# Widening matmul moved to a full 128-row selector and cleared span buffer, with SBUF freed by merging scratch tensors

A Trainium2 kernel in raw Bass, reviewed for correctness before it was run.

## The reference

~~~python
import numpy as np
import jax
import jax.numpy as jnp
def _softmax(x, axis=-1):
    return jax.nn.softmax(x, axis=axis)
def _gelu(x):
    return jax.nn.gelu(x, approximate=True)
def _silu(x):
    return jax.nn.silu(x)
def _sigmoid(x):
    return jax.nn.sigmoid(x)
def _layernorm(x, axis=-1, eps=1e-05):
    m = jnp.mean(x, axis=axis, keepdims=True)
    v = jnp.var(x, axis=axis, keepdims=True)
    return (x - m) / jnp.sqrt(v + eps)
def _scatter_add(tgt, idx, src, axis=0):
    return tgt.at[idx].add(src)
def _segment_sum(src, seg, n):
    return jax.ops.segment_sum(src, seg, n)
kernel_name = 'mk_cond_resid_d1_seqx_r2_9e0c90'
def setup_inputs(seed: int=0):
    np.random.seed(seed)
    _w = jnp.asarray
    def _rec_inputs():
        import jax
        import jax.numpy as jnp
        _rk = jax.random.key(seed)
        x = -0.0003929 + 0.9999 * jax.random.normal(jax.random.fold_in(_rk, 1), (2, 2048, 512), jnp.float32)
        _lenS = 2048 - jax.random.randint(jax.random.fold_in(_rk, 7), (2,), 0, max(1, 2048 // 4) + 1, jnp.int32)
        _lenS2 = 2048 - jax.random.randint(jax.random.fold_in(_rk, 8), (2,), 0, max(1, 2048 // 4) + 1, jnp.int32)
        cond_2048 = 0.00782532 + 1.00527 * jax.random.normal(jax.random.fold_in(_rk, 11), (2, 1024), jnp.float32)
        return (x, cond_2048)
    x, cond_2048 = _rec_inputs()
    def _L0_cond_setup():
        import jax, jax.numpy as jnp
        import numpy as np
        B, S, D_MODEL, D_INNER, D_STATE = (4, 2048, 512, 1024, 16)
        key = jax.random.key(seed)
        ks = jax.random.split(key, 12)
        inp = {'x': jax.random.normal(ks[0], (B, S, D_MODEL), jnp.float32), 't_emb': jax.random.normal(ks[1], (B, D_INNER), jnp.float32), 'W_in': jax.random.normal(ks[2], (2 * D_INNER, D_MODEL), jnp.float32) * 0.02, 'W_conv': jax.random.normal(ks[3], (D_INNER, 1, 4), jnp.float32) * 0.1, 'b_conv': jnp.zeros((D_INNER,), jnp.float32), 'ln_g': jnp.ones((D_INNER,), jnp.float32), 'ln_b': jnp.zeros((D_INNER,), jnp.float32), 'W_xproj': jax.random.normal(ks[4], (3 * D_STATE, D_INNER), jnp.float32) * 0.02, 'W_dt': jax.random.normal(ks[5], (D_STATE, D_STATE), jnp.float32) * 0.01, 'b_dt': jax.random.uniform(ks[6], (D_STATE,), jnp.float32) * 0.1, 'A_log': jax.random.normal(ks[7], (D_STATE,), jnp.float32) * 0.1, 'D': jnp.ones((D_INNER,), jnp.float32) * 0.1, 'W_out': jax.random.normal(ks[8], (D_MODEL, D_INNER), jnp.float32) * 0.02}
        return inp
    _L0_cond_all = _L0_cond_setup()
    _L0_cond_in = {k: v for k, v in _L0_cond_all.items() if k in ('W_in', 'W_conv', 'b_conv', 'ln_g', 'ln_b', 'W_xproj', 'W_dt', 'b_dt', 'A_log', 'D', 'W_out')}
    del _L0_cond_all
    return {'x': x, 'cond_2048': cond_2048, 'L0_cond_W_in': _L0_cond_in['W_in'], 'L0_cond_W_conv': _L0_cond_in['W_conv'], 'L0_cond_b_conv': _L0_cond_in['b_conv'], 'L0_cond_ln_g': _L0_cond_in['ln_g'], 'L0_cond_ln_b': _L0_cond_in['ln_b'], 'L0_cond_W_xproj': _L0_cond_in['W_xproj'], 'L0_cond_W_dt': _L0_cond_in['W_dt'], 'L0_cond_b_dt': _L0_cond_in['b_dt'], 'L0_cond_A_log': _L0_cond_in['A_log'], 'L0_cond_D': _L0_cond_in['D'], 'L0_cond_W_out': _L0_cond_in['W_out']}
def reference(x, cond_2048, L0_cond_W_in, L0_cond_W_conv, L0_cond_b_conv, L0_cond_ln_g, L0_cond_ln_b, L0_cond_W_xproj, L0_cond_W_dt, L0_cond_b_dt, L0_cond_A_log, L0_cond_D, L0_cond_W_out):
    import jax
    import jax.numpy as jnp
    def _L0_cond_ref(x, t_emb, W_in, W_conv, b_conv, ln_g, ln_b, W_xproj, W_dt, b_dt, A_log, D, W_out):
        import jax, jax.numpy as jnp
        import numpy as np
        B, S, D_MODEL, D_INNER, D_STATE = (4, 2048, 512, 1024, 16)
        d_inner = W_conv.shape[0]
        d_state = A_log.shape[0]
        xr, gate = jnp.split(x @ W_in.T, 2, axis=-1)
        xr = xr + t_emb[:, None, :]
        xc = jax.lax.conv_general_dilated(xr.transpose(0, 2, 1), W_conv, (1,), [(3, 0)], feature_group_count=d_inner, dimension_numbers=('NCH', 'OIH', 'NCH')) + b_conv[None, :, None]
        xc = jax.nn.silu(xc).transpose(0, 2, 1)
        mu = xc.mean(-1, keepdims=True)
        var = xc.var(-1, keepdims=True)
        xn = (xc - mu) / jnp.sqrt(var + 1e-05) * ln_g + ln_b
        Bm, Cm, dt = jnp.split(xn @ W_xproj.T, 3, axis=-1)
        dt = jnp.tanh(dt @ W_dt.T + b_dt) * 0.01
        A = -jnp.tanh(A_log)
        Ad = 1.0 + dt * A
        Bd = Bm * jnp.minimum(jnp.linalg.norm(xn, axis=-1, keepdims=True), 1.0)
        h0 = jnp.zeros((xn.shape[0], d_state, d_inner), xn.dtype)
        def step(h, inputs):
            ad, bd, xt, ct = inputs
            h = jnp.clip(h * ad[:, :, None] + bd[:, :, None] * xt[:, None, :], -10.0, 10.0)
            yt = jnp.einsum('bd,bdh->bh', ct, h)
            return (h, yt)
        _, ys = jax.lax.scan(step, h0, (Ad.transpose(1, 0, 2), Bd.transpose(1, 0, 2), xn.transpose(1, 0, 2), Cm.transpose(1, 0, 2)))
        y = ys.transpose(1, 0, 2) + D * xn
        return y * jax.nn.silu(gate) @ W_out.T
    x = x + _L0_cond_ref(x, cond_2048, L0_cond_W_in, L0_cond_W_conv, L0_cond_b_conv, L0_cond_ln_g, L0_cond_ln_b, L0_cond_W_xproj, L0_cond_W_dt, L0_cond_b_dt, L0_cond_A_log, L0_cond_D, L0_cond_W_out)
    return x
_drawn_inputs = setup_inputs
def setup_inputs(seed=0):
    import zlib
    import numpy as np
    out = dict(_drawn_inputs(seed))
    spreads = {'L0_cond_b_conv': (0.0, 0.1),
     'L0_cond_ln_g': (1.0, 0.2),
     'L0_cond_ln_b': (0.0, 0.1),
     'L0_cond_D': (0.10000000149011612, 0.6)}
    factors = {'L0_cond_W_dt': 8.0, 'L0_cond_b_dt': 8.0, 'L0_cond_A_log': 8.0}
    for name, (base, spread) in spreads.items():
        noise = np.random.default_rng([zlib.crc32(name.encode()), seed]).standard_normal(out[name].shape)
        drawn = base * np.exp(spread * noise) if base else spread * noise
        out[name] = jnp.asarray(drawn.astype(out[name].dtype))
    for name, factor in factors.items():
        out[name] = (out[name] * factor).astype(out[name].dtype)
    return out
~~~

## The kernel before

This version passed the check below.

Parts that the change does not touch are left out, as marked.

~~~python
import numpy as np
import concourse.bass as bass
from concourse import mybir
from contextlib import ExitStack
BATCH, SEQ, DM, DI, NS, TAPS = 2, 2048, 512, 1024, 16, 4
P = 128
DB = DI // P
CB = DM // P
STEPS = BATCH * SEQ // P
SUB = 32
NSUB = P // SUB
NQ = 4
QN = NS // NQ
TILES = DB * NQ
BANK = 512
CLIP = 10.0
WS = 64.0
EPS = 1e-5
RING = 4
AHEAD = 2
LAG = 4
HOLD = 4
def shape_constants():
# ... lines 24 to 27 left out
    sub = np.tile(sub, (NSUB, 1))
    heads = np.array([P - 1] + [SUB * jj for jj in range(1, NSUB)])
    prefix = ((s[:, None] <= heads[None, :]) & (s[:, None] >= 1)).astype(np.float32)
    low = np.where((s % SUB) >= NS, -1.0, 0.0).astype(np.float32)[:, None]
    c128 = np.concatenate([np.eye(P, dtype=np.float32), tri, sub, prefix, -prefix, low], axis=1)
    carry = np.zeros((2, NS, NSUB, NS, SUB), np.float16)
    for n in range(NS):
        carry[:, n, 1:, n, :] = 1.0
        carry[:, n, 0, n, 0] = 1.0
    ones = np.ones((1, NSUB * DI), np.float16)
    return {"c128": c128, "carry": carry.reshape(2 * NS, -1), "ones16": ones}
SEMS = """
xT_in xT_high xT_low diag_set w_piece0 w_piece1 w_piece2 w_piece3 w_high w_low
res_in out_done0 out_done1 const_in fixed_in
xstack_in0 xstack_in1 stack_in0 stack_in1 bound_out bound_in0 bound_in1
gw_ready sums_ready sums_taken halo_set prep prepared act_prep
filled low_copied bounded scanned weighed flipped
xr_ready xr_taken xt_ready xt_taken z_ready z_taken zT_ready zT_taken dt_ready dt_taken
mb_ready mb_taken nb_ready nb_taken carry_ready carry_taken lend_set
hend_ready hend_taken yT_ready yT_taken gate_ready gate_taken
out_ready out_taken
conv_ready halo_saved conv_taken stats aggr rstd moments z1 zb ad scan_p recip weighted bound16 bound_all
norm_in xa xg xn_done xh_done xl_done yT_high squares root nrm nb16 tt_done xd_done xd_used kend_done c_out c_in
y_gated h1_done carry16
h0_ready h0_taken h1_in0 h1_in1 decay0 h1_high h1_low
""".split()
def build(nc, A, out, scratch, r_dram, c_dram):
    F, H = mybir.dt.float32, mybir.dt.float16
    ALU, ACT = mybir.AluOpType, mybir.ActivationFunctionType
    with ExitStack() as S:
        def sb(name, shape, dt=F):
            return S.enter_context(nc.sbuf_tensor(name, shape, dt))
        sem = {n: S.enter_context(nc.semaphore(n)) for n in SEMS}
        w_in = sb("w_in", [P, 2, CB, 2 * DI], H)
        w_out = sb("w_out", [P, 2, DB, DM], H)
        c128 = sb("c128_sb", [P, 2 * P + SUB + 2 * NSUB + 1])
# ... lines 64 to 69 left out
        cols = sb("cols_sb", [P, DB, 3 + TAPS + BATCH])
        small = sb("small_sb", [NS, 3 * NS + 2])
        row_g = sb("row_g", [P, DI])
        row_b = sb("row_b", [P, DI])
        row_d = sb("row_d", [P, DI])
        gw = sb("gw", [P, DB, 3 * NS])
        sums = sb("sums", [P, 2, 3 * NS])
        conv_b = sb("conv_b", [P, BATCH, DB])
        a01 = sb("a01", [NS, 2])
        halfs = sb("halfs", [P, 2])
        unit = sb("unit", [NS, 1])
        idle = sb("idle", [P, 2])
        zeros = sb("zeros", [NS, P])
        xf = sb("xf", [P, CB, P])
        x16 = sb("x16", [P, 2, 2, CB, P], H)
        xr = sb("xr", [P, BATCH, DB, TAPS - 1 + P])
        diag = sb("diag", [P, TAPS, DB, P])
        yT = sb("yT", [P, 2, DB, P], H)
        xc = sb("xc", [P, DI])
        ws = sb("ws", [P, 5, DB])
        xn = sb("xn", [P, 2, DI])
        wx, bw = (xn[:, i, 0:3 * NS * DB].rearrange("p (c m) -> p c m", c=DB) for i in range(2))
        xh = sb("xh", [P, DI], H)
        xl = sb("xl", [P, DI], H)
        st = sb("st", [P, 2, 6])
        mom = sb("mom", [P, 2])
        tiny = sb("tiny", [P, 8])
        z = sb("z", [P, 3 * NS])
        z1 = sb("z1", [P, 3 * NS])
        zT = sb("zT", [NS, 3, P])
        th = sb("th", [NS, P])
        ad = sb("ad", [NS, P])
        first_decay = sb("first_decay", [NS, 1])
        pf = sb("pf", [NS, 2, P])
        p_end = sb("p_end", [NS, 2])
        bc = sb("bc", [NS, 2, 2, P])
        bnd16 = sb("bnd16", [NS, 2, 2, P], H)
        mT = sb("mT", [P, 2, P])
        nbh = sb("nbh", [P, NS], H)
        nbl = sb("nbl", [P, NS], H)
        bqm = sb("bqm", [P, 2, NSUB, 2, NS], H)
        tth = sb("tth", [P, NS, SUB], H)
        ttl = sb("ttl", [P, NS, SUB], H)
        h1 = sb("h1", [NS, DI])
        pack = sb("pack", [SUB + 2, 2, DI])
        lend = pack[0:NS]
        spans = pack[SUB:SUB + 2].rearrange("h q d -> h (q d)").bitcast(H).rearrange("h (q c) -> h q c", q=2)
        one2 = sb("one2", [SUB + 2, P], H)[SUB:SUB + 2]
        h16 = yT[0:NS].rearrange("n h c t -> n h (c t)")
        ch = xh
        cc = xl
        xs = sb("xs", [P, 2, NSUB, DI], H)
        ts = sb("ts", [P, 2, NSUB, NS * SUB], H)
        low = sb("low", [P, RING, BANK])
        ks = sb("ks", [P, 2, NS, P])
        kend = sb("kend", [P, 2, DB, NS])
        crep = sb("crep", [P, 2, NS, P])
        prod = sb("prod", [P, HOLD, QN, P])
        gate = sb("gate", [P, DI])
        ones = gate[:, 0:P]
        xd = xc
        res = sb("res", [P, DM])
        ps_fill = S.enter_context(nc.psum_tensor("ps_fill", [P, RING, BANK], F))
        ps_y = S.enter_context(nc.psum_tensor("ps_y", [P, 2, BANK], F))
        ps_job = S.enter_context(nc.psum_tensor("ps_job", [P, 2, BANK], F))
        def since(eng, name, value):
            if isinstance(value, int) and value <= 0:
                return
            eng.wait_ge(sem[name], value)
        JOBS = [(0, 2, "z", 0, 1, 1), (3, 1, "yT", 0, -1, 2),
# ... lines 140 to 150 left out
        LAST = {(name, i): first + parts - 1 for first, parts, name, i, _, _ in JOBS}
        Z_AT = 24
        GATED_AT = (2 * (TILES // 2 - 1 + LAG) + 2, 2 * (LAG - 1) + 2)
        BANK_OF = {(name, i): m % 2 for m, (_, _, name, i, _, _) in enumerate(JOBS)}
# ... lines 155 to 179 left out
        STAGED = len(staged)
# ... lines 181 to 189 left out
        N_CONST = 16 * 4
        N_FIXED = 16 * 9
        N_XSTACK = 16 * 3 * NSUB
        N_STACK = 16 * (3 * NSUB + NSUB - 1)
        N_BOUND = 16 * 3
# ... lines 195 to 202 left out
        def _(sp):
# ... lines 204 to 213 left out
            def later_loads():
# ... lines 215 to 224 left out
                for n in range(STAGED, len(pieces)):
                    sp.wait_ge(sem["w_high"], n - STAGED + 1)
                    sp.wait_ge(sem["w_low"], n - STAGED + 1)
                    load_piece(n)
            def body(k, p):
# ... lines 230 to 233 left out
                if exists(k, 2):
                    b, c = chunk(2)
                    since(sp, "xT_high", k + 2)
                    since(sp, "xT_low", k + 2)
                    sp.dma_start(xf[:], xT_dram[b, :, :, bass.ds(c * P, P)]).then_inc(sem["xT_in"], 16)
                if isinstance(k, int) and k == -2:
                    later_loads()
# ... lines 241 to 245 left out
                if exists(k, 1):
# ... lines 247 to 251 left out
                    for jj in range(NSUB):
                        a = SUB * jj
                        sp.dma_start(xs[1:SUB, pn, jj], xh[a + 1:a + SUB]).then_inc(xstack, 16)
                        sp.dma_start(xs[SUB + 1:2 * SUB, pn, jj], xh[a + 1:a + SUB]).then_inc(xstack, 16)
                    sp.wait_ge(sem["xl_done"], j + 1)
                    for jj in range(NSUB):
                        a = SUB * jj
                        sp.dma_start(xs[2 * SUB:3 * SUB, pn, jj], xl[a:a + SUB]).then_inc(xstack, 16)
                if exists(k, -1):
                    b, c = chunk(-1)
                    sp.wait_ge(sem["out_taken"], k)
                    sp.dma_start(out[b, bass.ds(c * P, P), :], res[:]).then_inc(sem[f"out_done{b}"], 16)
                if exists(k, 1):
                    sp.wait_ge(sem["weighted"], j + 1)
                    if isinstance(k, int) and k == -1:
                        sp.wait_ge(sem["w_low"], CB)
                        sp.wait_ge(sem["w_high"], CB)
                    since(sp, "c_in", 16 * j)
                    sp.dma_start(c_dram.rearrange("o (n t) -> (o n) t", n=NS), bc[:, pn, 1]).then_inc(sem["c_out"], 16)
                    sp.wait_ge(sem["bound_all"], 2 * (j + 1))
                    for h in range(2):
                        sp.dma_start(scratch[h].rearrange("j n t -> n j t"),
                                     bnd16[:, h, 0].rearrange("n (j t) -> n j t", j=NSUB)
                                     ).then_inc(sem["bound_out"], 16)
                    sp.dma_start(r_dram.rearrange("h n t -> n h t"), bnd16[:, :, 1]).then_inc(sem["bound_out"], 16)
                    sp.wait_ge(sem["c_out"], 16 * (j + 1))
                    sp.dma_start(crep[:, pn].rearrange("d n t -> d (n t)"), c_dram.broadcast_to([P, NS * P])
                                 ).then_inc(sem["c_in"], 16)
                    sp.wait_ge(sem["bound_out"], 48 * (j + 1))
                    for h in range(2):
                        sp.dma_start(ts[SUB * h:SUB * h + 1, pn].rearrange("o j c -> o (j c)"),
                                     scratch[h].rearrange("(o j) n t -> o (j n t)", o=1)
                                     ).then_inc(sem[f"bound_in{pn}"], 16)
                    sp.dma_start(spans[:, pn], r_dram.rearrange("h n t -> h (n t)")).then_inc(sem[f"bound_in{pn}"], 16)
                    sp.wait_ge(sem["h1_low"], j + 1)
                    for h in range(2):
                        row = 3 * SUB + NS * h
                        sp.dma_start(xs[row:row + NS, pn, 0], h16[:, h]).then_inc(sem[f"h1_in{pn}"], 16)
                    sp.wait_ge(sem["tt_done"], 2 * (j + 1))
                    for jj in range(NSUB):
                        a = SUB * jj
                        for r, half in ((0, tth), (SUB, ttl), (2 * SUB, tth)):
                            lead = 0 if r == 2 * SUB else 1
                            sp.dma_start(ts[r + lead:r + SUB, pn, jj],
                                         half[a + lead:a + SUB].rearrange("s n t -> s (n t)")).then_inc(stack, 16)
                    sp.wait_ge(sem["carry_taken"], 2 * j + 2)
                    for jj in range(1, NSUB):
                        sp.dma_start(xs[3 * SUB:P, pn, jj], cc[SUB * jj:SUB * jj + SUB]).then_inc(stack, 16)
            steps(sp, body)
            for b in range(BATCH):
# ... lines 302 to 305 left out
        def _(pe):
            mm = nc.tensor.matmul
            tr = nc.tensor.transpose
            pe.wait_ge(sem["const_in"], N_CONST)
# ... lines 310 to 315 left out
            pe.wait_ge(sem["sums_taken"], 1)
            pe.wait_ge(sem["w_low"], CB)
            pe.wait_ge(sem["w_high"], CB)
            PASSES = ((0, 0), (0, 1), (1, 0))
            def job(k, p, m, part):
# ... lines 321 to 386 left out
            def inputs(j, q, name, i):
                if name in ("xr", "gate"):
                    pe.wait_ge(sem["xT_high"], j + 1)
                    pe.wait_ge(sem["xT_low"], j + 1)
                elif name == "conv":
                    if isinstance(j, int) and j == 0:
                        pe.wait_ge(sem["diag_set"], TAPS)
                    pe.wait_ge(sem["xr_taken"], 2 * j + i + 1)
                elif name == "xt":
# ... lines 396 to 405 left out
                elif name in ("mb", "nb"):
                    pe.wait_ge(sem["weighted"], j + 1)
                elif name == "carry":
                    pe.wait_ge(sem["nb_taken"], j + 1)
# ... lines 410 to 415 left out
                elif name == "out":
                    if isinstance(j, int) and j == 0:
                        pe.wait_ge(sem["w_low"], len(pieces))
                    pe.wait_ge(sem["yT_taken"], 2 * (j + 1))
            def fill(k, p, s):
                g = TILES * k + s
                u, q = divmod(s, NQ)
                if s == 0:
                    if isinstance(k, int) and k == 0:
                        pe.wait_ge(sem["fixed_in"], N_FIXED)
                    pe.wait_ge(sem[f"xstack_in{p}"], N_XSTACK * pair(k, p, 0))
                    pe.wait_ge(sem[f"stack_in{p}"], N_STACK * pair(k, p, 0))
                    pe.wait_ge(sem[f"bound_in{p}"], N_BOUND * pair(k, p, 0))
                    pe.wait_ge(sem[f"h1_in{p}"], N_H1 * pair(k, p, 0))
                since(pe, "scanned", g - RING + 1)
                o = ps_fill[:, s % RING].rearrange("d (n t) -> d n t", n=QN)
                for jj in range(NSUB):
                    last = mm(o[:, :, SUB * jj:SUB * (jj + 1)], xs[:, p, jj, u * P:(u + 1) * P],
                              ts[:, p, jj, q * QN * SUB:(q + 1) * QN * SUB].rearrange("s (n t) -> s n t", n=QN),
                              start=(jj == 0), stop=(jj == NSUB - 1))
                last.then_inc(sem["filled"], 1)
            def widen(k, p, s):
                q = s % NQ
                pe.wait_ge(sem["low_copied"], TILES * k + s + 1)
                mm(ps_fill[:, s % RING], one2, spans[:, p, q * BANK:(q + 1) * BANK], start=False, stop=True,
                   skip_group_check=True).then_inc(sem["bounded"], 1)
            def base(k, p, i):
                half = slice(i * BANK, (i + 1) * BANK)
                since(pe, "y_gated", 2 * (k - 1) + i + 1)
                mm(ps_y[:, i], mT[:, p], xn[:, p, half], start=True, stop=False)
            def skip(k, p, i):
                if i == 0:
                    pe.wait_ge(sem["xd_done"], k + 1)
                last = mm(ps_y[:, i], ident, xd[:, i * BANK:(i + 1) * BANK], start=False, stop=False)
                if i == 1:
                    last.then_inc(sem["xd_used"], 1)
            def flip(k, p, s):
# ... lines 453 to 459 left out
                for e in range(QN):
                    last = mm(ps_y[:, u // 4, cut], prod[:, s % HOLD, e, :], ident, start=False,
                              stop=(u % 4 == 3 and q == 3 and e == QN - 1), is_transpose=True)
                last.then_inc(sem["flipped"], 1)
            def jobs_at(k, p, point):
# ... lines 465 to 486 left out
        def _(act):
            copy, act_fn = nc.scalar.copy, nc.scalar.activation
            act.wait_ge(sem["const_in"], N_CONST)
            act.wait_ge(sem["halo_set"], 2)
            act_fn(tiny[:, 7:8], cols[:, 0, 0:1], ACT.Silu).then_inc(sem["act_prep"], 1)
            act_fn(a01[:, 0:1], small[:, 3 * NS + 1:3 * NS + 2], ACT.Tanh).then_inc(sem["act_prep"], 1)
            def split_high(n):
                act.wait_ge(sem[f"w_piece{n % STAGED}"], 16 * (n // STAGED + 1))
                high = pieces[n][1]
                act_fn(high, staged_like(n, high), ACT.Identity, scale=WS).then_inc(sem["w_high"], 1)
            for n in range(CB):
                split_high(n)
                if n == 1:
                    act.wait_ge(sem["sums_ready"], 2)
                    copy(sums[:], ps_fill[:, 0:2, 0:3 * NS]).then_inc(sem["sums_taken"], 1)
            def bank(name, i=0):
                return ps_job[:, BANK_OF[name, i]]
            def side(k, p, point):
# ... lines 505 to 508 left out
                if point == 16 and exists(k, 1):
# ... lines 510 to 513 left out
                    act_fn(xn[:, q], xc[:], ACT.Identity, scale=tiny[:, 1:2],
                           bias=tiny[:, 3:4]).then_inc(sem["xa"], 1)
                for i in at("yT", -1):
                    take("yT", i, -1, 2)
                    if exists(k, 0):
                        act.wait_ge(sem[f"h1_in{p}"], N_H1 * pair(k, p, 0))
                    copy(yT[:, 0, 4 * i:4 * i + 4, :],
                         bank("yT", i).rearrange("d (e t) -> d e t", e=4)).then_inc(sem["yT_high"], 1)
                for i in at("gate", 0):
                    take("gate", i, 0, 2)
                    since(act, "yT_ready", 2 * (k - 1) + i + 1)
                    act_fn(gate[:, i * BANK:(i + 1) * BANK], bank("gate", i), ACT.Silu, scale=1 / WS
                           ).then_inc(sem["gate_taken"], 1)
                if point == 23 and exists(k, 1):
                    j, q = k + 1, (p + 1) % 2
                    act.wait_ge(sem["xn_done"], j + 1)
                    since(act, "carry_taken", 2 * j)
                    act_fn(ch[:], xn[:, q], ACT.Square, accum_out=tiny[:, 4:5]).then_inc(sem["squares"], 1)
                    act.wait_ge(sem["squares"], j + 1)
                    act_fn(xh[:], xn[:, q], ACT.Identity).then_inc(sem["xh_done"], 1)
                if point == Z_AT and exists(k, 1):
                    act.wait_ge(sem["nrm"], k + 2)
                    act.wait_ge(sem["z1"], k + 2)
                    act_fn(z[:, 0:NS], z[:, 0:NS], ACT.Identity, scale=tiny[:, 6:7]).then_inc(sem["zb"], 1)
                if point == 26 and exists(k, 2):
                    act.wait_ge(sem["xT_in"], 16 * (k + 3))
                    since(act, "gate_ready", 2 * (k + 1))
                    copy(x16[:, p, 0], xf[:]).then_inc(sem["xT_high"], 1)
                for _ in at("zT", 1, 1):
                    take("zT", 0, 1, 1)
                    since(act, "weighted", k + 1)
                    copy(zT[:], bank("zT")[0:NS, 0:3 * P].rearrange("n (e t) -> n e t", e=3)
                         ).then_inc(sem["zT_taken"], 1)
                for _ in at("dt", 1, 1):
                    take("dt", 0, 1, 1)
                    act_fn(th[:], bank("dt")[0:NS, 0:P], ACT.Tanh, bias=small[:, 3 * NS:3 * NS + 1]
                           ).then_inc(sem["dt_taken"], 1)
                    act.wait_ge(sem["dt_taken"], k + 2)
                    since(act, "weighted", k + 1)
                    act_fn(ad[:], th[:], ACT.Identity, scale=a01[:, 1:2], bias=unit[:]).then_inc(sem["ad"], 1)
                if point == LAST["h0", 1] + 3 and exists(k, 1):
                    act.wait_ge(sem["h1_done"], k + 2)
                    since(act, "out_ready", k)
                    copy(h16[:, 0], h1[:]).then_inc(sem["h1_high"], 1)
                for i in at("xr", 2):
                    take("xr", i, 2, 2)
                    since(act, "z_ready", k + 1)
                    since(act, "xt_ready", 2 * (k + 1))
                    act_fn(xr[:, p, 4 * i:4 * i + 4, TAPS - 1:], bank("xr", i).rearrange("d (e t) -> d e t", e=4),
                           ACT.Identity, scale=1 / WS).then_inc(sem["xr_taken"], 1)
                for i in at("conv", 2):
                    take("conv", i, 2, 2)
# ... lines 566 to 568 left out
                    for e in range(4):
                        d = 4 * i + e
                        last = act_fn(xr[:, p, d, TAPS - 1:], bank("conv", i)[:, e * P:(e + 1) * P], ACT.Silu,
                                      bias=conv_b[:, p, d:d + 1])
                    last.then_inc(sem["conv_taken"], 1)
                for i in at("xt", 2):
                    take("xt", i, 2, 2)
                    since(act, "xa", k + 2)
                    since(act, "xd_used", k + 1)
                    copy(xc[:, i * BANK:(i + 1) * BANK], bank("xt", i)).then_inc(sem["xt_taken"], 1)
                for i in at("carry", 1):
                    take("carry", i, 1, 2)
                    act.wait_ge(sem[f"xstack_in{1 - p}"], N_XSTACK * pair(k, p, 1))
                    half = slice(i * BANK, (i + 1) * BANK)
                    copy(ch[:, half], bank("carry", i)).then_inc(sem["carry16"], 1)
                    since(act, "hend_taken", 2 * k)
                    copy(lend[:, 1 - p, half], bank("carry", i)[0:NS]).then_inc(sem["lend_set"], 1)
                for _ in at("nb", 1, 1):
                    act.wait_ge(sem["nb16"], 2 * (k + 2))
# ... lines 588 to 601 left out
            def body(k, p):
                def copy_low(k, s):
                    act.wait_ge(sem["filled"], TILES * k + s + 1)
                    copy(low[:, s % RING], ps_fill[:, s % RING]).then_inc(sem["low_copied"], 1)
                for s in range(TILES):
                    if s + AHEAD < TILES and exists(k, 0):
                        copy_low(k, s + AHEAD)
                    elif s + AHEAD >= TILES and exists(k, 1):
                        copy_low(k + 1, s + AHEAD - TILES)
                    side(k, p, 2 * s)
                    side(k, p, 2 * s + 1)
                if isinstance(k, int) and k == -1:
                    for n in range(CB, len(pieces)):
                        split_high(n)
            steps(act, body)
        @block.vector
        def _(dve):
            tt, tsc, stt = nc.vector.tensor_tensor, nc.vector.tensor_scalar, nc.vector.scalar_tensor_tensor
            nc.vector.memset(ones, 1.0)
            nc.vector.memset(unit[:], 1.0)
            nc.vector.memset(one2, 1.0)
            nc.vector.memset(zeros[:], 0.0)
            nc.vector.memset(halfs[:, 0:1], -0.5)
            nc.vector.memset(halfs[:, 1:2], 0.5)
            nc.vector.memset(pf[:, 1, 0:1], 1.0)
            nc.vector.memset(bnd16[:, :, :, 0:1], 0.0)
            nc.vector.memset(p_end[:], 1.0).then_inc(sem["prep"], 1)
            dve.wait_ge(sem["const_in"], N_CONST)
            tt(gw[:], wx, cols[:, :, 0:1].broadcast_to([P, DB, 3 * NS]), ALU.mult).then_inc(sem["gw_ready"], 1)
            tt(bw, wx, cols[:, :, 1:2].broadcast_to([P, DB, 3 * NS]), ALU.mult).then_inc(sem["gw_ready"], 1)
            tap0 = 3
            tt(ws[:, 0, :], cols[:, :, tap0], cols[:, :, tap0 + 1], ALU.add).then_inc(sem["prepared"], 1)
            tt(ws[:, 1, :], cols[:, :, tap0 + 2], cols[:, :, tap0 + 3], ALU.add).then_inc(sem["prepared"], 1)
            dve.wait_ge(sem["prepared"], 2)
            tt(ws[:, 2, :], ws[:, 0, :], ws[:, 1, :], ALU.add).then_inc(sem["prepared"], 1)
            dve.wait_ge(sem["prepared"], 3)
            for b in range(BATCH):
                cond = cols[:, :, 3 + TAPS + b]
                tt(ws[:, 3 + b, :], ws[:, 2, :], cond, ALU.mult).then_inc(sem["prepared"], 1)
                dve.wait_ge(sem["prepared"], 4 + b)
                tt(conv_b[:, b, :], ws[:, 3 + b, :], cols[:, :, 2], ALU.add)
                tsc(xr[:, b, :, 0:TAPS - 1],
                    cols[:, :, 3 + TAPS + b:4 + TAPS + b].broadcast_to([P, DB, TAPS - 1]),
                    -1.0, None, ALU.mult).then_inc(sem["halo_set"], 1)
            dve.wait_ge(sem["act_prep"], 2)
            tsc(a01[:, 1:2], a01[:, 0:1], -0.01, None, ALU.mult).then_inc(sem["prepared"], 1)
            dve.wait_ge(sem["prepared"], 6)
            def split_low(n):
                dve.wait_ge(sem["w_high"], n + 1)
                _, high, low = pieces[n]
                stt(low, staged_like(n, low), WS, high, ALU.mult, ALU.subtract).then_inc(sem["w_low"], 1)
            for n in range(CB):
                split_low(n)
            def bank(name, i=0):
                return ps_job[:, BANK_OF[name, i]]
            def side(k, p, point):
                j, q = k + 1, (p + 1) % 2
                if point == 0 and exists(k, 1):
                    dve.wait_ge(sem["xt_taken"], 2 * (j + 1))
                    nc.vector.bn_stats(st[:, 0], xc[:, 0:BANK]).then_inc(sem["stats"], 1)
                    nc.vector.bn_stats(st[:, 1], xc[:, BANK:]).then_inc(sem["stats"], 1)
                    dve.wait_ge(sem["stats"], 2 * (j + 1))
                    since(dve, "xa", j)
                    nc.vector.memset(tiny[:, 7:8], 0.0)
                    nc.vector.bn_aggr(mom[:], st[:].rearrange("p a b -> p (a b)")).then_inc(sem["aggr"], 1)
                    dve.wait_ge(sem["aggr"], j + 1)
                    tsc(tiny[:, 0:1], mom[:, 1:2], EPS, None, ALU.add)
                    tsc(tiny[:, 2:3], mom[:, 0:1], -1.0, None, ALU.mult).then_inc(sem["norm_in"], 1)
                if point == 2 and exists(k, 1):
                    dve.wait_ge(sem["norm_in"], j + 1)
                    dve.wait_ge(sem["z_ready"], j + 1)
                    stt(z1[:], sums[:, 0, :], tiny[:, 2:3], bank("z")[:, 0:3 * NS], ALU.mult, ALU.add
                        ).then_inc(sem["z_taken"], 1)
                if point == 7 and exists(k, 1):
                    dve.wait_ge(sem["rstd"], j + 1)
                    tsc(tiny[:, 3:4], tiny[:, 2:3], tiny[:, 1:2], None, ALU.mult).then_inc(sem["moments"], 1)
                    dve.wait_ge(sem["z_taken"], j + 1)
                    since(dve, "zT_ready", j)
                    since(dve, "h0_ready", 2 * j)
                    stt(z[:], z1[:], tiny[:, 1:2], sums[:, 1, :], ALU.mult, ALU.add).then_inc(sem["z1"], 1)
                if point == LAST["dt", 0] + 1 and exists(k, 1):
                    dve.wait_ge(sem["ad"], j + 1)
                    nc.vector.tensor_tensor_scan(pf[:, 1, 1:], ad[:, 1:], zeros[:, 1:], 1.0,
                                                 ALU.mult, ALU.add).then_inc(sem["scan_p"], 1)
                    dve.wait_ge(sem["scan_p"], j + 1)
                    nc.vector.reciprocal(pf[:, 0], pf[:, 1]).then_inc(sem["recip"], 1)
                    if not first_chunk(j):
                        since(dve, "h0_taken", 2 * (k + 1))
                    tt(first_decay[:], ad[:, 0:1], p_end[:, q:q + 1], ALU.mult).then_inc(sem["decay0"], 1)
                    dve.wait_ge(sem["recip"], j + 1)
                    dve.wait_ge(sem["decay0"], j + 1)
                    nc.vector.tensor_copy(p_end[:, q:q + 1], pf[:, 1, P - 1:P])
                    since(dve, "c_out", 16 * (j - 1))
                    tt(bc[:, q, 0], zT[:, 0], pf[:, 0], ALU.mult)
                    tt(bc[:, q, 1], zT[:, 1], pf[:, 1], ALU.mult).then_inc(sem["weighted"], 1)
                    since(dve, "bound_out", 48 * j)
                    for v, clip in enumerate((-CLIP, 2 * CLIP)):
                        tsc(bnd16[:, 0, v, 1:], pf[:, 0, 1:], clip, None, ALU.mult).then_inc(sem["bound16"], 1)
                    for v, clip in enumerate((-CLIP, 2 * CLIP)):
                        dve.wait_ge(sem["bound16"], 2 * j + v + 1)
                        stt(bnd16[:, 1, v, 1:], pf[:, 0, 1:], clip, bnd16[:, 0, v, 1:], ALU.mult,
                            ALU.subtract).then_inc(sem["bound_all"], 1)
                if point == LAST["mb", 0] and exists(k, 1):
                    dve.wait_ge(sem["mb_ready"], j + 1)
                    since(dve, "flipped", TILES * k)
                    tt(mT[:, q], bank("mb")[:, 0:P], tri, ALU.mult).then_inc(sem["mb_taken"], 1)
                if point == LAST["nb", 0] and exists(k, 1):
                    dve.wait_ge(sem["nb_ready"], j + 1)
# ... lines 710 to 712 left out
                    dve.wait_ge(sem["nb16"], 2 * j + 1)
                    stt(nbl[:], b[:, 0:NS], -1.0, nbh[:], ALU.mult, ALU.subtract).then_inc(sem["nb16"], 1)
                for i in range(2):
                    if point != LAST["hend", i] or not exists(k, -1):
# ... lines 717 to 723 left out
                    stt(h1[:, half], lend[:, (k - 1) % 2 if isinstance(k, int) else (p + 1) % 2, half], -1.0,
                        bank("hend", i)[0:NS], ALU.mult, ALU.add).then_inc(sem["hend_taken"], 1)
                for i in range(2):
                    if point != LAST["h0", i] + 1 or not exists(k, 1):
                        continue
                    half = slice(i * BANK, (i + 1) * BANK)
                    dve.wait_ge(sem["h0_ready"], 2 * j + i + 1)
                    if first_chunk(j):
                        since(dve, "h1_high", j)
                        since(dve, "h1_low", j)
                        nc.vector.tensor_copy(h1[:, half], bank("h0", i)[0:NS]).then_inc(sem["h0_taken"], 1)
                    else:
                        dve.wait_ge(sem["hend_taken"], 2 * k)
# ... lines 737 to 757 left out
                if point == LAST["out", 0] and exists(k, -1):
                    dve.wait_ge(sem["out_ready"], k)
                    dve.wait_ge(sem["res_in"], 16 * k)
                    stt(res[:], bank("out"), 1 / WS, res[:], ALU.mult, ALU.add).then_inc(sem["out_taken"], 1)
            def gated(k, p, i):
                half = slice(i * BANK, (i + 1) * BANK)
# ... lines 764 to 766 left out
            def body(k, p):
# ... lines 768 to 791 left out
                if isinstance(k, int) and k == -1:
                    for n in range(CB, len(pieces)):
                        split_low(n)
                    dve.wait_ge(sem["w_low"], len(pieces))
            steps(dve, body)
        @block.gpsimd
        def _(pool):
# ... lines 799 to 801 left out
            for tap in range(TAPS):
                tt(diag[:, tap], ident.rearrange("a (o b) -> a o b", o=1).broadcast_to([P, DB, P]),
                   cols[:, :, 3 + tap:4 + tap].broadcast_to([P, DB, P]), ALU.mult).then_inc(sem["diag_set"], 1)
            def body(k, p):
                j, q = k + 1, (p + 1) % 2
                for s in range(TILES):
# ... lines 808 to 811 left out
                    if s == 1 and exists(k, 1):
                        pool.wait_ge(sem["norm_in"], j + 1)
                        since(pool, "z1", j)
                        tt(tiny[:, 1:2], tiny[:, 0:1], halfs[:, 0:1], ALU.pow).then_inc(sem["rstd"], 1)
                    if s == 7 and exists(k, 1):
                        pool.wait_ge(sem["xa"], j + 1)
                        tt(xn[:, q], xn[:, q], row_g[:], ALU.mult).then_inc(sem["xg"], 1)
                        pool.wait_ge(sem["xg"], j + 1)
                        tt(xn[:, q], xn[:, q], row_b[:], ALU.add).then_inc(sem["xn_done"], 1)
                    if s == 10 and exists(k, 1):
                        pool.wait_ge(sem["squares"], j + 1)
                        tt(tiny[:, 5:6], tiny[:, 4:5], halfs[:, 1:2], ALU.pow).then_inc(sem["root"], 1)
                        pool.wait_ge(sem["root"], j + 1)
                        carrier(p)
                        tsc(tiny[:, 6:7], tiny[:, 5:6], 1.0, 0.0, ALU.min, ALU.max).then_inc(sem["nrm"], 1)
                        pool.wait_ge(sem["xh_done"], j + 1)
                        since(pool, f"stack_in{1 - q}", N_STACK * pair(k, p, 0))
                        tt(xl[:], xn[:, q], xh[:], ALU.subtract).then_inc(sem["xl_done"], 1)
                    if s == 13 and exists(k, 2):
                        pool.wait_ge(sem["xT_high"], k + 3)
                        tt(x16[:, p, 1], xf[:], x16[:, p, 0], ALU.subtract).then_inc(sem["xT_low"], 1)
                    if s == 9 and exists(k, 0):
                        if exists(k, 1):
# ... lines 835 to 859 left out
_OUT = "out_dram"
def kernel(x, cond_2048, L0_cond_W_in, L0_cond_W_conv, L0_cond_b_conv, L0_cond_ln_g, L0_cond_ln_b,
           L0_cond_W_xproj, L0_cond_W_dt, L0_cond_b_dt, L0_cond_A_log, L0_cond_D, L0_cond_W_out):
    import concourse.bacc as bacc
    from concourse.bass_utils import run_bass_kernel_spmd
    def col(v):
# ... lines 866 to 868 left out
    arrays = {
        "x": np.asarray(x),
        "xT": np.asarray(x).transpose(0, 2, 1),
        "w_inT": np.asarray(L0_cond_W_in).T,
        "w_outT": np.asarray(L0_cond_W_out).T,
        "wxT": np.asarray(L0_cond_W_xproj).T,
        "cols": np.concatenate([col(L0_cond_ln_g), col(L0_cond_ln_b), col(L0_cond_b_conv), taps, cond], axis=2),
        "small": np.concatenate([np.asarray(L0_cond_W_dt).T, np.zeros((NS, 2 * NS), np.float32),
                                 np.asarray(L0_cond_b_dt)[:, None],
                                 np.asarray(L0_cond_A_log)[:, None]], axis=1),
        "rows": np.stack([np.asarray(v) for v in (L0_cond_ln_g, L0_cond_ln_b, L0_cond_D)]),
        **shape_constants(),
    }
    nc = bacc.Bacc("TRN2", target_bir_lowering=False, num_devices=1, dynamic_dma_scratch_size=1024)
    ins, aps = {}, {}
    for name, a in arrays.items():
        a = np.ascontiguousarray(a)
        ins[f"in_{name}"] = a
        aps[name] = nc.dram_tensor(f"in_{name}", a.shape, mybir.dt.from_np(a.dtype), kind="ExternalInput").ap()
    out = nc.dram_tensor(_OUT, (BATCH, SEQ, DM), mybir.dt.float32, kind="ExternalOutput").ap()
    scratch = nc.dram_tensor("bounds_dram", (2, NSUB, NS, SUB), mybir.dt.float16, kind="Internal").ap()
    r_dram = nc.dram_tensor("spans_dram", (2, NS, P), mybir.dt.float16, kind="Internal").ap()
    c_dram = nc.dram_tensor("c_dram", (1, NS * P), mybir.dt.float32, kind="Internal").ap()
    build(nc, aps, out, scratch, r_dram, c_dram)
    r = run_bass_kernel_spmd(nc, [ins], core_ids=[0])
    return np.asarray(r.results[0][_OUT])
~~~

## The change

The matmul in `widen` previously contracted over two rows held at partition 32 inside a packed tensor. The new version gives the spans their own full-height tensor, zero except for two data rows at partitions 64 and 65, and multiplies it by `pick`, a 128x128 selector that holds ones in the same two rows. To pay for the larger tensor, `zeros` becomes a view of cleared span rows, `z1` and `th` are folded into `z` and `ad`, and the dynamic DMA scratch shrinks. A new semaphore, `spans_clear`, orders the clearing of both tensors before the ones are written and before the first span load lands.

~~~diff
--- before.py
+++ after.py
@@ -36,9 +36,9 @@
         carry[:, n, 0, n, 0] = 1.0
     ones = np.ones((1, NSUB * DI), np.float16)
     return {"c128": c128, "carry": carry.reshape(2 * NS, -1), "ones16": ones}
 SEMS = """
-xT_in xT_high xT_low diag_set w_piece0 w_piece1 w_piece2 w_piece3 w_high w_low
+xT_in xT_high xT_low diag_set spans_clear w_piece0 w_piece1 w_piece2 w_piece3 w_high w_low
 res_in out_done0 out_done1 const_in fixed_in
 xstack_in0 xstack_in1 stack_in0 stack_in1 bound_out bound_in0 bound_in1
 gw_ready sums_ready sums_taken halo_set prep prepared act_prep
 filled low_copied bounded scanned weighed flipped
@@ -78,9 +78,8 @@
         a01 = sb("a01", [NS, 2])
         halfs = sb("halfs", [P, 2])
         unit = sb("unit", [NS, 1])
         idle = sb("idle", [P, 2])
-        zeros = sb("zeros", [NS, P])
         xf = sb("xf", [P, CB, P])
         x16 = sb("x16", [P, 2, 2, CB, P], H)
         xr = sb("xr", [P, BATCH, DB, TAPS - 1 + P])
         diag = sb("diag", [P, TAPS, DB, P])
@@ -94,11 +93,9 @@
         st = sb("st", [P, 2, 6])
         mom = sb("mom", [P, 2])
         tiny = sb("tiny", [P, 8])
         z = sb("z", [P, 3 * NS])
-        z1 = sb("z1", [P, 3 * NS])
         zT = sb("zT", [NS, 3, P])
-        th = sb("th", [NS, P])
         ad = sb("ad", [NS, P])
         first_decay = sb("first_decay", [NS, 1])
         pf = sb("pf", [NS, 2, P])
         p_end = sb("p_end", [NS, 2])
@@ -110,12 +107,12 @@
         bqm = sb("bqm", [P, 2, NSUB, 2, NS], H)
         tth = sb("tth", [P, NS, SUB], H)
         ttl = sb("ttl", [P, NS, SUB], H)
         h1 = sb("h1", [NS, DI])
-        pack = sb("pack", [SUB + 2, 2, DI])
-        lend = pack[0:NS]
-        spans = pack[SUB:SUB + 2].rearrange("h q d -> h (q d)").bitcast(H).rearrange("h (q c) -> h q c", q=2)
-        one2 = sb("one2", [SUB + 2, P], H)[SUB:SUB + 2]
+        lend = sb("lend", [NS, 2, DI])
+        spans = sb("spans", [P, 2, NS * P], H)
+        pick = sb("pick", [P, P], H)
+        zeros = spans[0:NS, 0, 0:2 * P].bitcast(F)
         h16 = yT[0:NS].rearrange("n h c t -> n h (c t)")
         ch = xh
         cc = xl
         xs = sb("xs", [P, 2, NSUB, DI], H)
@@ -281,9 +278,11 @@
                     for h in range(2):
                         sp.dma_start(ts[SUB * h:SUB * h + 1, pn].rearrange("o j c -> o (j c)"),
                                      scratch[h].rearrange("(o j) n t -> o (j n t)", o=1)
                                      ).then_inc(sem[f"bound_in{pn}"], 16)
-                    sp.dma_start(spans[:, pn], r_dram.rearrange("h n t -> h (n t)")).then_inc(sem[f"bound_in{pn}"], 16)
+                    if isinstance(k, int) and k == -1:
+                        sp.wait_ge(sem["spans_clear"], 1)
+                    sp.dma_start(spans[2 * SUB:2 * SUB + 2, pn], r_dram.rearrange("h n t -> h (n t)")).then_inc(sem[f"bound_in{pn}"], 16)
                     sp.wait_ge(sem["h1_low"], j + 1)
                     for h in range(2):
                         row = 3 * SUB + NS * h
                         sp.dma_start(xs[row:row + NS, pn, 0], h16[:, h]).then_inc(sem[f"h1_in{pn}"], 16)
@@ -436,9 +435,9 @@
                 last.then_inc(sem["filled"], 1)
             def widen(k, p, s):
                 q = s % NQ
                 pe.wait_ge(sem["low_copied"], TILES * k + s + 1)
-                mm(ps_fill[:, s % RING], one2, spans[:, p, q * BANK:(q + 1) * BANK], start=False, stop=True,
+                mm(ps_fill[:, s % RING], pick[:], spans[:, p, q * BANK:(q + 1) * BANK], start=False, stop=True,
                    skip_group_check=True).then_inc(sem["bounded"], 1)
             def base(k, p, i):
                 half = slice(i * BANK, (i + 1) * BANK)
                 since(pe, "y_gated", 2 * (k - 1) + i + 1)
@@ -545,13 +544,13 @@
                     copy(zT[:], bank("zT")[0:NS, 0:3 * P].rearrange("n (e t) -> n e t", e=3)
                          ).then_inc(sem["zT_taken"], 1)
                 for _ in at("dt", 1, 1):
                     take("dt", 0, 1, 1)
-                    act_fn(th[:], bank("dt")[0:NS, 0:P], ACT.Tanh, bias=small[:, 3 * NS:3 * NS + 1]
+                    since(act, "weighted", k + 1)
+                    act_fn(ad[:], bank("dt")[0:NS, 0:P], ACT.Tanh, bias=small[:, 3 * NS:3 * NS + 1]
                            ).then_inc(sem["dt_taken"], 1)
                     act.wait_ge(sem["dt_taken"], k + 2)
-                    since(act, "weighted", k + 1)
-                    act_fn(ad[:], th[:], ACT.Identity, scale=a01[:, 1:2], bias=unit[:]).then_inc(sem["ad"], 1)
+                    act_fn(ad[:], ad[:], ACT.Identity, scale=a01[:, 1:2], bias=unit[:]).then_inc(sem["ad"], 1)
                 if point == LAST["h0", 1] + 3 and exists(k, 1):
                     act.wait_ge(sem["h1_done"], k + 2)
                     since(act, "out_ready", k)
                     copy(h16[:, 0], h1[:]).then_inc(sem["h1_high"], 1)
@@ -618,10 +617,12 @@
         def _(dve):
             tt, tsc, stt = nc.vector.tensor_tensor, nc.vector.tensor_scalar, nc.vector.scalar_tensor_tensor
             nc.vector.memset(ones, 1.0)
             nc.vector.memset(unit[:], 1.0)
-            nc.vector.memset(one2, 1.0)
-            nc.vector.memset(zeros[:], 0.0)
+            dve.wait_ge(sem["spans_clear"], 2)
+            nc.vector.memset(pick[2 * SUB:2 * SUB + 2], 1.0)
+            nc.vector.memset(spans[:], 0.0).then_inc(sem["spans_clear"], 1)
+            nc.vector.memset(pick[:], 0.0).then_inc(sem["spans_clear"], 1)
             nc.vector.memset(halfs[:, 0:1], -0.5)
             nc.vector.memset(halfs[:, 1:2], 0.5)
             nc.vector.memset(pf[:, 1, 0:1], 1.0)
             nc.vector.memset(bnd16[:, :, :, 0:1], 0.0)
@@ -669,17 +670,17 @@
                     tsc(tiny[:, 2:3], mom[:, 0:1], -1.0, None, ALU.mult).then_inc(sem["norm_in"], 1)
                 if point == 2 and exists(k, 1):
                     dve.wait_ge(sem["norm_in"], j + 1)
                     dve.wait_ge(sem["z_ready"], j + 1)
-                    stt(z1[:], sums[:, 0, :], tiny[:, 2:3], bank("z")[:, 0:3 * NS], ALU.mult, ALU.add
+                    since(dve, "zT_ready", j)
+                    since(dve, "h0_ready", 2 * j)
+                    stt(z[:], sums[:, 0, :], tiny[:, 2:3], bank("z")[:, 0:3 * NS], ALU.mult, ALU.add
                         ).then_inc(sem["z_taken"], 1)
                 if point == 7 and exists(k, 1):
                     dve.wait_ge(sem["rstd"], j + 1)
                     tsc(tiny[:, 3:4], tiny[:, 2:3], tiny[:, 1:2], None, ALU.mult).then_inc(sem["moments"], 1)
                     dve.wait_ge(sem["z_taken"], j + 1)
-                    since(dve, "zT_ready", j)
-                    since(dve, "h0_ready", 2 * j)
-                    stt(z[:], z1[:], tiny[:, 1:2], sums[:, 1, :], ALU.mult, ALU.add).then_inc(sem["z1"], 1)
+                    stt(z[:], z[:], tiny[:, 1:2], sums[:, 1, :], ALU.mult, ALU.add).then_inc(sem["z1"], 1)
                 if point == LAST["dt", 0] + 1 and exists(k, 1):
                     dve.wait_ge(sem["ad"], j + 1)
                     nc.vector.tensor_tensor_scan(pf[:, 1, 1:], ad[:, 1:], zeros[:, 1:], 1.0,
                                                  ALU.mult, ALU.add).then_inc(sem["scan_p"], 1)
@@ -878,9 +879,9 @@
                                  np.asarray(L0_cond_A_log)[:, None]], axis=1),
         "rows": np.stack([np.asarray(v) for v in (L0_cond_ln_g, L0_cond_ln_b, L0_cond_D)]),
         **shape_constants(),
     }
-    nc = bacc.Bacc("TRN2", target_bir_lowering=False, num_devices=1, dynamic_dma_scratch_size=1024)
+    nc = bacc.Bacc("TRN2", target_bir_lowering=False, num_devices=1, dynamic_dma_scratch_size=256)
     ins, aps = {}, {}
     for name, a in arrays.items():
         a = np.ascontiguousarray(a)
         ins[f"in_{name}"] = a
~~~

## The check

The check is the build for the chip, then a run in the instruction-level simulator with its race detector on. The run must end, and the outputs must be finite and agree with the reference within bounds. The ways it can end:

A. it passes
B. a data race: two accesses to the same memory (SBUF, PSUM or DRAM) that nothing orders, a PSUM bank conflict among them
C. a semaphore race: a wait that different increments can meet, or an increment or clear that is not ordered with a wait and can change what the wait sees
D. deadlock or hang: instructions wait on each other for ever, whether the build finds the cycle, the simulator stops, or the run times out
E. NaN or inf turns up in an output or on the way
F. wrong values: finite, but they differ from the reference by more than the check allows
G. a read of memory that was never written or still holds another tile's data, or an access out of bounds
H. the build refuses the kernel: no space, an operand or instruction that the hardware rules do not allow, or a check of the builder such as low-precision accumulation
I. the chip stops the program with an error

## The review, before the run

**Startup on the vector engine (least trust).** The new semaphore `spans_clear` is raised in two places only, both in the vector prologue. In program order the new lines are:

- `dve.wait_ge(sem["spans_clear"], 2)`
- `nc.vector.memset(pick[2 * SUB:2 * SUB + 2], 1.0)`
- `nc.vector.memset(spans[:], 0.0).then_inc(sem["spans_clear"], 1)`
- `nc.vector.memset(pick[:], 0.0).then_inc(sem["spans_clear"], 1)`

The wait needs the value 2. The semaphore name is new in `SEMS`, and the diff adds no increment on SP, PE, ACT or Pool. Its only other use is SP's `sp.wait_ge(sem["spans_clear"], 1)`, which is also a wait. Both increments sit behind the wait on the same in-order instruction stream, so the value stays 0 and the vector engine stops at its third prologue step.

**What stops with it.**
- ACT needs `act.wait_ge(sem["halo_set"], 2)`, and the vector prologue raises that later.
- PE needs `sums_taken`, which ACT raises after `sums_ready`. It also needs `w_low`, which the vector engine raises.
- If no wait in the lines left out stops it earlier, Pool can write `diag`, but then needs `norm_in` from the vector engine.
- SP can start early loads, but its body depends on `weighted`, `bound_all` and the split weights.

No engine can free the vector engine, so the run cannot end.

**Order of the memsets.** If the wait were simply deleted, `pick[:]` would be zeroed after its two rows were set to one. The widening matmul would then add nothing and the clip bounds would be wrong. The working order is clear `spans`, clear `pick`, wait for 2, then write the ones. The hang comes before this second fault can show.

**SBUF space.** Summing the visible allocations gives about 221,420 bytes per partition before.
- `lend` and `spans` take 16,384 bytes against 8,192 for `pack`.
- `pick` replaces `one2` at equal size.
- Dropping `zeros`, `z1` and `th` returns 1,216 bytes.

The new total is about 228,396 bytes, plus 256 of scratch. That fits under the 229,376 active bytes on the Trainium skill's SBUF page, with little to spare. Hidden allocations or padding leave a small risk of a build refusal.

**Shapes and dtypes.** `spans[0:NS, 0, 0:2 * P].bitcast(F)` is 16 by 128 fp32, as the scan needs. `pick[:]` and `spans[:, p, ...]` both span 128 partitions and start at 0. The product has 512 columns, one bank. The memset at partition 64 starts on a quadrant boundary.

**Span contents.** The DMA writes only rows 64 and 65, so the `zeros` view on rows 0 to 15 stays clear. One memset covers both parities, so SP's single wait at `k == -1` is enough. Fill waits for `bound_in` before `widen` reads the spans.

**`z` in place.** The waits on `zT_ready` and `h0_ready` moved to point 2, ahead of the first write to `z`. The second write waits on `z_taken`. Safe.

**`ad` in place.** `since(act, "weighted", k + 1)` now precedes the Tanh write, so the previous scan and `first_decay` have read `ad`. The second activation waits on `dt_taken`, and DVE still waits on `ad`. Safe.

**Numerics.** With correct ones, the 126 added rows contribute 0 times 0. Nothing unwritten is read.

Chances: A 1%, B 1%, C 1%, D 94%, E 0%, F 1%, G 0%, H 2%, I 0%.

Forecast: D

## The result

The version deadlocked.

~~~text
DeadlockException: Deadlock detected!
simulate(): machine quiescent with 34 timeline(s) still parked — deadlock:
  core 0 I-4764: parked on SemWait { wait: SyncWait { sync_type: semaphore, id: 126, ant_name: Some("halo_set"), wait_mode: sem_ge_imm, wait_value: Some(2), wait_reg: None }, receive_overhead_ns: 8 }
  core 0 I-4765: parked on DeviceAcquire { device: Engine { engine: Activation, component: WAIT_STAGE }, role: OTHER, parts: DeviceParts { mask: 65535, mode: 0 } }
  core 0 I-4767: parked on DeviceAcquire { device: Engine { engine: Activation, component: WAIT_STAGE }, role: OTHER, parts: DeviceParts { mask: 65535, mode: 0 } }
  core 0 I-4769: parked on DeviceAcquire { device: Engine { engine: Activation, component: WAIT_STAGE }, role: OTHER, parts: DeviceParts { mask: 65535, mode: 0 } }
  core 0 I-4771: parked on DeviceAcquire { device: Engine { engine: Activation, component: WAIT_STAGE }, role: OTHER, parts: DeviceParts { mask: 65535, mode: 0 } }
  core 0 I-4773: parked on DeviceAcquire { device: Engine { engine: Activation, component: WAIT_STAGE }, role: OTHER, parts: DeviceParts { mask: 65535, mode: 0 } }
  core 0 I-4775: parked on DeviceAcquire { device: Engine { engine: Activation, component: WAIT_STAGE }, role: OTHER, parts: DeviceParts { mask: 65535, mode: 0 } }
  core 0 I-4777: parked on DeviceAcquire { device: Engine { engine: Activation, component: WAIT_STAGE }, role: OTHER, parts: DeviceParts { mask: 65535, mode: 0 } }
  core 0 I-4779: parked on DeviceAcquire { device: Engine { engine: Activation, component: WAIT_STAGE }, role: OTHER, parts: DeviceParts { mask: 65535, mode: 0 } }
  core 0 I-4786: parked on DeviceAcquire { device: Engine { engine: Activation, component: ISSUE_QUEUE }, role: OTHER, parts: DeviceParts { mask: 65535, mode: 0 } }
  core 0 I-485: parked on SemWait { wait: SyncWait { sync_type: semaphore, id: 127, ant_name: Some("prep"), wait_mode: sem_ge_imm, wait_value: Some(1), wait_reg: None }, receive_overhead_ns: 12 }
  core 0 I-6001: parked on SemWait { wait: SyncWait { sync_type: semaphore, id: 104, ant_name: Some("spans_clear"), wait_mode: sem_ge_imm, wait_value: Some(2), wait_reg: None }, receive_overhead_ns: 7 }
  core 0 I-6002: parked on DeviceAcquire { device: Engine { engine: DVE, component: WAIT_STAGE }, role: OTHER, parts: DeviceParts { mask: 65535, mode: 0 } }
  core 0 I-6003: parked on DeviceAcquire { device: Engine { engine: DVE, component: WAIT_STAGE }, role: OTHER, parts: DeviceParts { mask: 65535, mode: 0 } }
  cor
~~~

## The repair

A later version passed the same check. Against the failing version:

~~~diff
--- before.py
+++ after.py
@@ -612,22 +612,22 @@
                 if isinstance(k, int) and k == -1:
                     for n in range(CB, len(pieces)):
                         split_high(n)
             steps(act, body)
         @block.vector
         def _(dve):
             tt, tsc, stt = nc.vector.tensor_tensor, nc.vector.tensor_scalar, nc.vector.scalar_tensor_tensor
             nc.vector.memset(ones, 1.0)
             nc.vector.memset(unit[:], 1.0)
+            nc.vector.memset(spans[:], 0.0).then_inc(sem["spans_clear"], 1)
+            nc.vector.memset(pick[:], 0.0).then_inc(sem["spans_clear"], 1)
             dve.wait_ge(sem["spans_clear"], 2)
             nc.vector.memset(pick[2 * SUB:2 * SUB + 2], 1.0)
-            nc.vector.memset(spans[:], 0.0).then_inc(sem["spans_clear"], 1)
-            nc.vector.memset(pick[:], 0.0).then_inc(sem["spans_clear"], 1)
             nc.vector.memset(halfs[:, 0:1], -0.5)
             nc.vector.memset(halfs[:, 1:2], 0.5)
             nc.vector.memset(pf[:, 1, 0:1], 1.0)
             nc.vector.memset(bnd16[:, :, :, 0:1], 0.0)
             nc.vector.memset(p_end[:], 1.0).then_inc(sem["prep"], 1)
             dve.wait_ge(sem["const_in"], N_CONST)
             tt(gw[:], wx, cols[:, :, 0:1].broadcast_to([P, DB, 3 * NS]), ALU.mult).then_inc(sem["gw_ready"], 1)
             tt(bw, wx, cols[:, :, 1:2].broadcast_to([P, DB, 3 * NS]), ALU.mult).then_inc(sem["gw_ready"], 1)
             tap0 = 3
~~~

## Why

**The fault.** In the vector prologue of the failing version, the code order is:

1. `nc.vector.memset(ones, 1.0)`
2. `nc.vector.memset(unit[:], 1.0)`
3. `dve.wait_ge(sem["spans_clear"], 2)`
4. `nc.vector.memset(pick[2 * SUB:2 * SUB + 2], 1.0)`
5. `nc.vector.memset(spans[:], 0.0).then_inc(sem["spans_clear"], 1)`
6. `nc.vector.memset(pick[:], 0.0).then_inc(sem["spans_clear"], 1)`

The waiter is step 3. The only two increments of the semaphore are steps 5 and 6, later in the same engine's stream. `spans_clear` is a new name and the diff adds no other increment. Its one other use, SP's `sp.wait_ge(sem["spans_clear"], 1)`, is also a wait. The count is therefore 0 when 2 is needed, and the vector engine waits for its own later instructions.

**How the message follows.**
- I-6001 is parked on `spans_clear` with `wait_value: Some(2)`. The vector wait is the only one that asks for 2.
- I-6002 and I-6003 are parked on the DVE `WAIT_STAGE`, so they are queued on that engine.
- I-4764 is parked on `halo_set` at 2. ACT waits there in `act.wait_ge(sem["halo_set"], 2)`. The two increments are in the vector engine's `for b in range(BATCH)` loop, below step 3 in the vector stream. ACT waits for the vector engine, and the lines on the Activation device queue behind.
- I-485 is parked on `prep` at 1. Its increment is on `nc.vector.memset(p_end[:], 1.0)`, also below step 3.

So `halo_set` and `prep` are consequences. The root is the one wait whose holder stands behind it on its own engine.

**The repair.** It moves steps 5 and 6 above step 3 and changes nothing else. Both increments can now complete, the count reaches 2 and the wait passes. This cures the fault: no wait was weakened or removed.

The same move also corrects the order of the data. In the failing order, ones were to be written to rows 64 and 65 of `pick`, and the whole of `pick` zeroed afterwards. An all-zero selector would make the product in `widen` zero. Deleting the wait alone would thus have ended the hang and left that second fault (not run). In the repaired order the wait stands between the zeroing and the ones, which write the same bytes.

**What has nothing to do with it.** These parts of the change stand unchanged in the version that passed:
- the `spans`, `lend` and `zeros` layout;
- SP's wait for 1 and the DMA to rows 64 and 65;
- `pick[:]` in `widen`;
- `z1` folded into `z`, and `th` into `ad`;
- `dynamic_dma_scratch_size=256`.

**Not settled.** The message is cut off after 14 of 34 parked timelines, so it does not settle where PE, SP and Pool stood. The wait on `prep` is in no printed line, and its engine is not named.

## On a chip

Yes, the kernel would hang on a chip too (not run): the engine would wait before the only instructions that raise the semaphore it waits for, provided the semaphore starts at 0. This rests on the code and on the Trainium skill's page "Debugging Trainium Hangs", which lists an unsatisfiable set of semaphore waits as a cause of kernel hangs and the execution timeout as what follows.

## The review in hindsight

The review named the fault and chose the right letter. The deciding step was to list every use of the new semaphore and place it in code order: "Both increments sit behind the wait on the same in-order instruction stream, so the value stays 0". Following `halo_set` to ACT matched the parked I-4764.

Its remark that deleting the wait would leave `pick` zeroed agrees with the repair, which changes both orders in one move. The outcome of such a deletion was not run.

One detail depends on lines left out of the print. "Pool can write `diag`, but then needs `norm_in` from the vector engine" holds there on the condition that no wait in the lines left out stops Pool earlier, and lines ahead of the `diag` loop are left out. The message shows an instruction parked on `prep`, whose wait is in no printed line. The message does not name its engine. Its id, I-485, lies below those of ACT (I-4764) and the vector engine (I-6001); if ids follow code order, it belongs to SP or PE and not to Pool, whose block comes last. So the printed lines neither confirm nor refute how far Pool gets. The conclusion does not depend on this.

The concern about SBUF space was real arithmetic but no obstacle: the failure came from the simulator, and the repaired version passed with the same allocations.

## What to carry to other kernels

When a change adds a semaphore, list every increment and every wait by engine and code order, and check that each wait's increments can be issued without passing that wait. A wait for more than the semaphore's starting count cannot be met if everything that raises the semaphore is executed after that wait in the waiting engine's own stream. When a buffer is cleared whole and then partly filled, read the order clear, wait, fill, because an order mistake can hide a wrong value behind a hang. In a deadlock message, look first for the parked wait whose increment stands later in the same stream; other parked waits may only follow from it.
